# A change to a kernel

A Trainium2 kernel in raw Bass. Each change is traced through the code before it is run; then its result is given, and at the end why.

## The inputs

From the reference program:

~~~python
kernel_name = 'mk_seq_postln_d1_jaxref_r8_8682ca'
_drawn_inputs = setup_inputs
def setup_inputs(seed: int=0):
    np.random.seed(seed)
    _w = jnp.asarray
    def _L0_attn_setup():
        import jax, jax.numpy as jnp
        import numpy as np
        import math
        B, T, E = (1, 256, 128)
        H = 16
        D = E // H
        L = 64
        key = jax.random.key(seed)
        ks = jax.random.split(key, 7)
        s = lambda fan: 1.0 / math.sqrt(fan)
        return {'hidden_states': jax.random.normal(ks[0], (B, T, E), dtype=jnp.float32), 'Wq': jax.random.normal(ks[1], (E, E), dtype=jnp.float32) * s(E), 'Wk_down': jax.random.normal(ks[2], (L, E), dtype=jnp.float32) * s(E), 'Wv_down': jax.random.normal(ks[3], (L, E), dtype=jnp.float32) * s(E), 'q_to_latent': jax.random.normal(ks[4], (H, D, L), dtype=jnp.float32) * s(D), 'v_up': jax.random.normal(ks[5], (H, L, D), dtype=jnp.float32) * s(L), 'Wout': jax.random.normal(ks[6], (E, E), dtype=jnp.float32) * s(E)}
    _L0_attn_in = _L0_attn_setup()
    def _L0_ffn_setup():
        import jax, jax.numpy as jnp
        import numpy as np
        B, S, D = (4, 256, 128)
        E, H, TOP_K = (8, 256, 2)
        key = jax.random.key(seed)
        k_x, k_g, k_w1, k_w2, k_w3 = jax.random.split(key, 5)
        s_d = 1.0 / np.sqrt(D)
        s_h = 1.0 / np.sqrt(H)
        return {'x': jax.random.normal(k_x, (B, S, D), dtype=jnp.float32), 'w_gate': jax.random.normal(k_g, (D, E), dtype=jnp.float32) * s_d, 'w1': jax.random.normal(k_w1, (E, D, H), dtype=jnp.float32) * s_d, 'w3': jax.random.normal(k_w3, (E, D, H), dtype=jnp.float32) * s_d, 'w2': jax.random.normal(k_w2, (E, H, D), dtype=jnp.float32) * s_h}
    _L0_ffn_in = _L0_ffn_setup()
    _d = {'L0_attn_hidden_states': _L0_attn_in['hidden_states'], 'L0_attn_Wq': _L0_attn_in['Wq'], 'L0_attn_Wk_down': _L0_attn_in['Wk_down'], 'L0_attn_Wv_down': _L0_attn_in['Wv_down'], 'L0_attn_q_to_latent': _L0_attn_in['q_to_latent'], 'L0_attn_v_up': _L0_attn_in['v_up'], 'L0_attn_Wout': _L0_attn_in['Wout'], 'L0_ffn_w_gate': _L0_ffn_in['w_gate'], 'L0_ffn_w1': _L0_ffn_in['w1'], 'L0_ffn_w3': _L0_ffn_in['w3'], 'L0_ffn_w2': _L0_ffn_in['w2']}
    _x0 = _d['L0_attn_hidden_states']
    _d['L0_attn_hidden_states'] = jax.random.normal(jax.random.fold_in(jax.random.key(seed), 1), (16, 512, 128), dtype=_x0.dtype)
    del _x0
    return _d
def setup_inputs(seed=0):
    import zlib
    import numpy as np
    out = dict(_drawn_inputs(seed))
    spreads = {}
    factors = {}
    for name, (base, spread) in spreads.items():
        noise = np.random.default_rng([zlib.crc32(name.encode()), seed]).standard_normal(out[name].shape)
        drawn = base * np.exp(spread * noise) if base else spread * noise
        out[name] = jnp.asarray(drawn.astype(out[name].dtype))
    for name, factor in factors.items():
        out[name] = (out[name] * factor).astype(out[name].dtype)
    return out
~~~

## The kernel

This version passes the check below. Parts that the changes do not touch are left out, as marked.

~~~python
import concourse.bass as bass
from concourse import mybir
from contextlib import ExitStack
FP32 = mybir.dt.float32
BF16 = mybir.dt.bfloat16
INT32 = mybir.dt.int32
UINT32 = mybir.dt.uint32
ALU = mybir.AluOpType
ACT = mybir.ActivationFunctionType
AX = mybir.AxisListType
P = 128
NEG = -1e30
EPS = 1e-5
PARTS = 3
Q_ROWS = [(0, 0, 3), (3, 1, 2), (5, 2, 1)]
K_ROWS = [(0, 0, 3), (3, 0, 2), (5, 0, 1)]
SLOTS = 6
MAX_ROW = 96
STACK = 3
class Batch:
    def __init__(self, turns, off, count):
        self.turns, self.off, self.count = turns, off, count
        self.num = turns * STACK + off
        self.buf = off % STACK
        self.round = turns + off // STACK
    def plus(self, k):
        return Batch(self.turns, self.off + k, self.count)
    @property
    def exists(self):
        return not isinstance(self.num, int) or 0 <= self.num < self.count
def wait(eng, sem, value):
    if not isinstance(value, int) or value > 0:
        eng.wait_ge(sem, value)
def wait_apart(eng, sem, value, passed):
    if not isinstance(value, int):
        eng.wait_ge(sem, value)
        eng.sem_inc(passed, 1)
    elif value > 0:
        eng.wait_ge(sem, value)
def over_batches(eng, count, step):
    full_from, full_to = 3, count - 2
    turns = (full_to - full_from) // STACK
    for b in range(-2, full_from):
        step(Batch(0, b, count))
    if turns:
        with eng.Fori(0, turns) as i:
            for u in range(STACK):
                step(Batch(i, full_from + u, count))
    for b in range(full_from + turns * STACK, count + 2):
        step(Batch(0, b, count))
def build(nc, hidden, Wq, Wk_down, Wv_down, q_to_latent, v_up, Wout, w_gate, w1, w3, w2, out):
    B, T, E = hidden.shape
    H, D, L = q_to_latent.shape
    TT = T // P
    QUAD = 4
    QUADS = H // QUAD
    HP = QUAD // 2
    EB = 10
    MB = EB // 2
    CT = 32
    SC = float(L) ** -0.5
    X = w_gate.shape[1]
    TOP = 2
    F = w1.shape[2]
    FC = F // P
    TOKENS = B * T
    REGION = TOKENS + P
    ROW = E + 2
    SPARE = X * REGION
    JOBS = -(-(TOP * TOKENS + X * (P - 1)) // P)
    JOBS += JOBS % 2
    NOWHERE = float(4 * TOKENS)
    xs_dram = nc.dram_tensor("expert_rows", (SPARE + P, ROW), FP32, kind="Internal").ap()
    y_dram = nc.dram_tensor("expert_results", (TOP * TOKENS, E), FP32, kind="Internal").ap()
    x1_dram = nc.dram_tensor("x1", (TOKENS, E), FP32, kind="Internal").ap()
    keep = ExitStack()
    base = keep.enter_context(nc.sbuf_tensor("next_row", [P, X], FP32))
    ident = keep.enter_context(nc.sbuf_tensor("ident", [P, P], FP32))
    eps_col = keep.enter_context(nc.sbuf_tensor("eps_col", [P, 1], FP32))
    region0 = keep.enter_context(nc.sbuf_tensor("region0", [P, X], FP32))
    job_x = keep.enter_context(nc.sbuf_tensor("job_x", [1, JOBS], INT32))
    job_row = keep.enter_context(nc.sbuf_tensor("job_row", [1, JOBS], INT32))
    probs = keep.enter_context(nc.sbuf_tensor("probs", [P, 2, EB, T], FP32))
# ... lines 84 to 86 left out
    with ctx:
        def sb(name, shape, dt=FP32):
            return ctx.enter_context(nc.sbuf_tensor(name, shape, dt))
        def ps(name, shape, dt=FP32):
            return ctx.enter_context(nc.psum_tensor(name, shape, dt))
        def sem(name):
            return ctx.enter_context(nc.semaphore(name))
        def sems(name, n):
            return [sem(f"{name}{i}") for i in range(n)]
        def dram(name, shape, dt=FP32):
            return nc.dram_tensor(name, shape, dt, kind="Internal").ap()
# ... lines 98 to 112 left out
        woutT = sb("woutT", [P, E])
        x_in = sb("x_in", [P, STACK, TT, E])
        x_res = sb("x_res", [P, STACK, TT, E])
        xT = sb("xT", [P, T])
        qk_parts = [sb("q_parts", [P, PARTS, T], BF16), sb("k_parts", [P, PARTS, T], BF16)]
        qk_rest = [sb("q_rest", [P, T]), sb("k_rest", [P, T])]
        q_stack = [sb(f"q_stack{i}", [P, H, T], BF16) for i in range(STACK)]
        k_stack = [sb(f"k_stack{i}", [P, H, T], BF16) for i in range(STACK)]
        v_aug = sb("v_aug", [P, STACK, TT * H * 2 * D + CT - 2 * D])
        part_max = sb("part_max", [P, QUADS * HP, 5, 4])
        row_max = sb("row_max", [P, H, TT])
# ... lines 124 to 138 left out
        before = sb("before", [P, P], BF16)
# ... lines 140 to 170 left out
        padding = sb("padding", [P, ROW])
        values_flat = v_aug[0:1].rearrange("p s n -> p (s n)")
        probs_flat = probs[0:1, 1].rearrange("p k t -> p (k t)")
        past_end, inside, first = [a.rearrange("p (j x) -> p j x", x=X) for a in (
# ... lines 175 to 182 left out
        s_wt = sem("weight_product_done")
        s_wc = sem("weight_copied")
        s_zero = sems("stacks_cleared", STACK)
        s_vones = sem("v_ones_made")
        s_xin = sems("x_in_loaded", STACK)
        s_xres = sems("x_res_loaded", STACK)
        s_xt = sem("x_transposed")
        s_xtc = sem("xT_copied")
        s_proj = sem("q_or_k_projected")
# ... lines 192 to 234 left out
        s_rr = sem("ranks_read")
        s_ro = sem("row_step")
        s_im = sem("image_doubled")
        s_rows = sem("rows_made")
        s_sct = sem("rows_scattered")
        s_pl = sem("plan_step")
        s_padi = sem("padding_rows_known")
        s_pad = sem("padding_stored")
        s_ew = sem("expert_weights_loaded")
        WEIGHTS = 8 * 16
        def exps(b, g, k):
            return (b.num * QUADS + g) * EB + k + 1
        def maxes(b, g, k):
            return (b.num * QUADS + g) * MB + k + 1
        TRI = 6
        def quad(b, g):
            return b.num * QUADS + g
        NX = STACK
        x_dram = hidden.rearrange("b (i p) e -> b p i e", p=P)
        x1_v = x1_dram.rearrange("(b i p) e -> b p i e", p=P, i=TT)
        def clear_stacks(eng, i):
            for n, stack in enumerate((q_stack[i], k_stack[i])):
                eng.memset(stack[:].rearrange("p h t -> p (h t)").bitcast(FP32), 0.0).then_inc(s_zero[i], 1)
            eng.wait_ge(s_zero[i], 2)
            eng.memset(k_stack[i][MAX_ROW:P], 1.0).then_inc(s_zero[i], 1)
            eng.wait_ge(s_zero[i], 3)
        block = ctx.enter_context(nc.Block())
        @block.sync
        def _(sp):
            sp.dma_start(wq_nat[:], Wq).then_inc(s_w, 16)
            sp.dma_start(wout_nat[:], Wout).then_inc(s_w, 16)
            sp.dma_start(qtl_nat[:], q_to_latent.rearrange("h d l -> (h d) l")).then_inc(s_w, 16)
            sp.dma_start(wkd[:], Wk_down).then_inc(s_w, 16)
            sp.dma_start(wg[:], w_gate).then_inc(s_w, 16)
            sp.dma_start(wvd[:], Wv_down).then_inc(s_w, 16)
            sp.dma_start(vup[:, 0:H // 2], v_up[0:H // 2].rearrange("h l d -> l h d")).then_inc(s_w, 16)
            sp.dma_start(vup[:, H // 2:H], v_up[H // 2:H].rearrange("h l d -> l h d")).then_inc(s_w, 16)
            def store_parts(b, w):
                sp.wait_ge(s_parts, 2 * b.num + w + 1)
                for p in range(PARTS):
                    sp.dma_start(parts_dram[w][b.buf][p].rearrange("d h t -> h d t"), qk_parts[w][:, p, :])\
                      .then_inc(s_pst[w][b.buf], 16)
            def load_stack(b, w):
                parts, rows, stack = parts_dram[w][b.buf], (Q_ROWS, K_ROWS)[w], (q_stack, k_stack)[w][b.buf]
                sp.wait_ge(s_pst[w][b.buf], PARTS * 16 * (b.round + 1))
                sp.wait_ge(s_zero[b.buf], 3)
                wait(sp, s_sc, exps(b.plus(-STACK), QUADS - 1, EB - 1))
                for first, part, n in rows:
                    dst = stack[first * D:(first + n) * D].rearrange("p h t -> p (h t)")
                    if w == 0:
                        src = parts[part:part + 1].rearrange("o d h t -> o d (h t)").broadcast_to([n, D, H * T])
                    else:
                        src = parts[part:part + n].rearrange("o d h t -> (o d) (h t)")
                    sp.dma_start(dst, src).then_inc(s_stk[b.buf], 16)
            def step(b):
                done, prev, nxt, far = b.plus(-2), b.plus(-1), b.plus(1), b.plus(2)
                if far.exists:
                    wait(sp, s_xt, far.num - STACK + 1)
                    sp.dma_start(x_in[:, far.buf], x_dram[far.num]).then_inc(s_xin[far.buf], 16)
                if prev.exists:
                    sp.dma_start(x_res[:, prev.buf], x_dram[prev.num]).then_inc(s_xres[prev.buf], 16)
                if done.exists:
                    sp.wait_ge(s_x1, done.num + 1)
                    sp.dma_start(x1_v[done.num], image[:, :, 0, 0:E]).then_inc(s_out, 16)
                if far.exists:
                    store_parts(far, 0)
                if prev.exists:
                    sp.wait_ge(s_oc, quad(prev, QUADS - 1) + 1)
                    dst = heads_dram[prev.buf].rearrange("(g q) r t -> q r g t", q=QUAD)
                    for q in range(QUAD):
                        sp.dma_start(dst[q], heads_out[CT * q:CT * q + D + 1]).then_inc(s_hd[prev.buf], 16)
                if far.exists:
                    load_stack(far, 0)
                if prev.exists:
                    sp.wait_ge(s_hd[prev.buf], QUAD * 16 * (prev.round + 1))
                    wait(sp, s_ht, prev.num)
                    sp.dma_start(denom[:], heads_dram[prev.buf][:, D, :].rearrange("h (c t) -> h c t", c=D))\
                      .then_inc(s_nd[prev.buf], 16)
                    sp.dma_start(numer[:], heads_dram[prev.buf][:, 0:D, :]).then_inc(s_nd[prev.buf], 16)
                if far.exists:
                    store_parts(far, 1)
                    load_stack(far, 1)
                if prev.exists:
                    sp.wait_ge(s_rd, prev.num + 1)
                    sp.dma_start(recip_dram[prev.buf].rearrange("h (c t) -> h c t", c=D), rden[:])\
                      .then_inc(s_rst[prev.buf], 16)
                    sp.wait_ge(s_rst[prev.buf], 16 * (prev.round + 1))
                    sp.dma_start(rden_all[:],
                                 recip_dram[prev.buf].rearrange("h (o t) -> h o t", o=1).broadcast_to([H, D, T]))\
                      .then_inc(s_rl[prev.buf], 16)
                if nxt.exists:
                    sp.wait_ge(s_nmp, nxt.num + 1)
                    for p in range(PARTS):
                        sp.dma_start(q_stack[nxt.buf][MAX_ROW + p:MAX_ROW + p + 1].rearrange("o h (i t) -> o (h i) t", i=TT),
                                     max_parts[:, p, :]).then_inc(s_nmd[nxt.buf], 16)
            over_batches(sp, B, step)
            sp.wait_ge(s_pv, QUADS * B)
# ... lines 332 to 344 left out
        def _(pool):
# ... lines 346 to 349 left out
                               pattern=[[-1, P]], channel_multiplier=1).then_inc(s_const, 1)
            pool.affine_select(out=ahead[:], in_=ahead[:], compare_op=ALU.is_ge, fill=NEG, base=0,
                               pattern=[[0, 2], [-1, P]], channel_multiplier=1).then_inc(s_const, 1)
            pool.wait_ge(s_const, 4)
            pool.tensor_copy(ident_bf[:], ident[:]).then_inc(s_const, 1)
            pool.memset(eps_col[:], EPS).then_inc(s_const, 1)
            pool.memset(ones_bf[:], 1.0).then_inc(s_const, 1)
            pool.memset(tmp_f[:], 1.0).then_inc(s_const, 1)
            pool.iota(iota_i[:], pattern=[[1, X]], base=0, channel_multiplier=0).then_inc(s_const, 1)
            pool.iota(dest_i[:], pattern=[[P, TT], [TOKENS, TOP]], base=0, channel_multiplier=1).then_inc(s_const, 1)
            pool.wait_ge(s_const, 10)
            pool.affine_select(out=tmp_f[:], in_=tmp_f[:], compare_op=ALU.is_gt, fill=0.0, base=0,
                               pattern=[[1, P]], channel_multiplier=-1).then_inc(s_const, 1)
            pool.wait_ge(s_const, 11)
            pool.tensor_copy(before[:], tmp_f[:]).then_inc(s_const, 1)
            pool.iota(iota_ji[:], pattern=[[1, JOBS]], base=0, channel_multiplier=0).then_inc(s_const, 1)
            pool.memset(ones_x[:], 1.0).then_inc(s_const, 1)
            pool.memset(padding[:], 0.0).then_inc(s_const, 1)
            pool.wait_ge(s_const, 15)
            pool.memset(padding[:, E + 1:E + 2], NOWHERE).then_inc(s_const, 1)
            for i in range(STACK):
                pool.memset(v_aug[:, i], 1.0).then_inc(s_vones, 1)
            for i in range(1, STACK):
                clear_stacks(pool, i)
            def step(b):
                prev, far, done = b.plus(-1), b.plus(2), b.plus(-2)
                def clear_future(g, pr):
                    k, pt = 5 * pr, probs[:, g % 2]
                    full = pt[:, k:k + 2, 0:P]
                    wait_apart(pool, s_exp, exps(b, g, k + 1), s_passed_pool)
                    pool.affine_select(out=full, in_=full, compare_op=ALU.is_ge, fill=0.0, base=0,
                                       pattern=[[0, 2], [1, P]], channel_multiplier=-1).then_inc(s_tri, 1)
                    odd = pt[:, k + 2:k + 4, 0:2 * P].rearrange("p e (i t) -> p e i t", i=2)
                    wait_apart(pool, s_exp, exps(b, g, k + 3), s_passed_pool)
                    pool.affine_select(out=odd, in_=odd, compare_op=ALU.is_ge, fill=0.0, base=0,
                                       pattern=[[0, 2], [0, 2], [1, P]], channel_multiplier=-1).then_inc(s_tri, 1)
                    both = pt[:, k + 4, :].rearrange("p (e t) -> p e t", e=2)[:, :, 0:P]
                    wait_apart(pool, s_exp, exps(b, g, k + 4), s_passed_pool)
                    pool.affine_select(out=both, in_=both, compare_op=ALU.is_ge, fill=0.0, base=0,
                                       pattern=[[0, 2], [1, P]], channel_multiplier=-1).then_inc(s_tri, 1)
                def last_part(w):
                    wait_apart(pool, s_mid, 2 * far.num + w + 1, s_passed_pool)
                    pool.tensor_tensor(qk_parts[w][:, 2, :], qk_rest[w][:], qk_parts[w][:, 1, :], ALU.subtract)\
                        .then_inc(s_parts, 1)
                def scatter(tiles):
                    wait_apart(pool, s_rows, done.num + 1, s_passed_pool)
                    wait_apart(pool, s_im, done.num + 1, s_passed_pool)
                    for i in tiles:
                        for j in range(TOP):
                            pool.indirect_dma_start(
                                out=xs_dram, out_offset=bass.IndirectOffsetOnAxis(ap=row_i[:, i, j:j + 1], axis=0),
                                in_=image[:, i, j, :], in_offset=None).then_inc(s_sct, 16)
                for g in range(QUADS):
                    for pr in range(HP):
                        if b.exists:
                            clear_future(g, pr)
                        if (g, pr) in ((0, 1), (1, 0)) and far.exists:
                            last_part(g)
                        if (g, pr) == (1, 1) and done.exists:
                            wait_apart(pool, s_x1, done.num + 1, s_passed_pool)
                            pool.tensor_copy(image[:, :, 1, 0:E], image[:, :, 0, 0:E]).then_inc(s_im, 1)
                        if (g, pr) == (2, 1) and prev.exists:
                            wait_apart(pool, s_rl[prev.buf], 16 * (prev.round + 1), s_passed_pool)
                            wait_apart(pool, s_nd[prev.buf], 2 * 16 * (prev.round + 1), s_passed_pool)
                            wait_apart(pool, s_op, prev.num, s_passed_pool)
                            pool.tensor_tensor(headsT[:], numer[:], rden_all[:], ALU.mult).then_inc(s_ht, 1)
                        if g == 3 and done.exists:
                            scatter(range(TT // HP * pr, TT // HP * (pr + 1)))
            over_batches(pool, B, step)
            pool.wait_ge(s_sct, TT * TOP * 16 * B)
        @block.tensor
        def _(pe):
            pe.wait_ge(s_w, WEIGHTS)
            pe.wait_ge(s_const, 3)
            pe.transpose(misc[:, 0:P], wq_nat[:], ident[:]).then_inc(s_wt, 1)
            pe.transpose(misc[:, P:2 * P], wout_nat[:], ident[:]).then_inc(s_wt, 1)
            pe.transpose(misc[0:L, 2 * P:3 * P], qtl_nat[:], ident[:]).then_inc(s_wt, 1)
            pe.wait_ge(s_wc, 3)
            pe.matmul(misc[:, 0:P], wkd[:], qtlT[:], start=True, stop=True).then_inc(s_wt, 1)
            pe.matmul(misc[:, P:2 * P], wvd[:], vup[:].rearrange("l h d -> l (h d)"), start=True, stop=True)\
              .then_inc(s_wt, 1)
            pe.wait_ge(s_wc, 5)
            pe.wait_ge(s_wc, 5)
            def score_unit(b, g, k):
                n = exps(b, g, k)
                if k == 0 and g == 0:
                    pe.wait_ge(s_nmd[b.buf], PARTS * 16 * (b.round + 1))
                wait(pe, s_exp, n - 2)
                bank, kk, pr = score[:, k % 2], k % 5, k // 5
                ks, qs = k_stack[b.buf], q_stack[b.buf]
                R = MAX_ROW + PARTS
                def mm(c0, j, h, start):
                    return pe.matmul(bank[:, c0:c0 + T - P * j], ks[0:R, h, P * j:P * j + P], qs[0:R, h, P * j:T],
                                     start=start, stop=True, skip_group_check=True)
                h0 = QUAD * g + 2 * pr
                if kk < 2:
                    last = mm(0, 0, h0 + kk, True)
                elif kk < 4:
                    mm(0, 3, h0 + kk - 2, True)
                    last = mm(P, 1, h0 + kk - 2, False)
                else:
                    mm(0, 2, h0, True)
                    last = mm(2 * P, 2, h0 + 1, False)
                last.then_inc(s_sc, 1)
            def max_bank(b, g, k):
# ... lines 455 to 459 left out
                bank, kk, pr = maxs[:, (g * MB + k // 2) % 2, k % 2], k % 5, k // 5
                ks, qs = k_stack[b.buf], q_stack[b.buf]
                def mm(c0, i, h, start):
                    pe.matmul(bank[:, c0:c0 + P * (i + 1)], qs[0:MAX_ROW, h, P * i:P * i + P],
                              ks[0:MAX_ROW, h, 0:P * (i + 1)], start=start, stop=False, skip_group_check=True)
                def mask(cols, n):
                    return pe.matmul(cols, ident_bf[:], ahead[:, 0:n], start=False, stop=True, skip_group_check=True)
# ... lines 467 to 480 left out
            def attend(b, g, j):
# ... lines 482 to 487 left out
                for q in range(QUAD):
# ... lines 489 to 496 left out
                    else:
                        src = pt[:, 5 * pr + 2 + e, 0:P]
                    last = pe.matmul(attn[CT * q:CT * (q + 1), P * j:T], v_aug[:, b.buf, v0:v0 + CT], src,
                                     start=j == 0, stop=j == TT - 1)
                if j == TT - 1:
                    last.then_inc(s_pv, 1)
            def small(b, g, k):
                prev, nxt, far = b.plus(-1), b.plus(1), b.plus(2)
                done = b.plus(-2)
                if (g, k) == (0, 0) and far.exists:
                    pe.wait_ge(s_xin[far.buf], 16 * (far.round + 1))
                    wait(pe, s_vc, far.num)
                    wait(pe, s_nmr, b.num + 1)
                    wait(pe, s_rr, done.num)
                    wait(pe, s_res, done.num + 1)
                    for i in range(TT):
                        last = pe.transpose(misc[:, P * i:P * i + P], x_in[:, far.buf, i, :], ident[:])
                    last.then_inc(s_xt, 1)
                if (g, k) in ((0, 3), (0, 7)) and far.exists:
                    w = int(k == 7)
                    if w == 0:
                        pe.wait_ge(s_xtc, far.num + 1)
# ... lines 519 to 533 left out
                    last.then_inc(s_x1t, 1)
                if (g, k) == (1, 9) and done.exists:
                    pe.wait_ge(s_x1tc, done.num + 1)
                    for i in range(TT):
                        last = pe.matmul(misc[:, X * i:X * i + X], x1T[:, P * i:P * i + P], wg[:], start=True, stop=True)
                    last.then_inc(s_lg, 1)
                if (g, k) == (2, 7) and done.exists:
                    pe.wait_ge(s_oh, done.num + 1)
                    n = 0
                    for j in range(TOP):
                        ch = chosen_bf[:, :, j, :]
                        pe.matmul(misc[:, 0:TT * X].rearrange("p (i x) -> p i x", i=TT), before[:], ch, start=j == 0, stop=False,
                                  skip_group_check=True)
                        for s in range(1, TT):
                            pe.matmul(misc[:, s * X:TT * X].rearrange("p (i x) -> p i x", x=X), ones_bf[:], ch[:, 0:TT - s],
                                      start=False, stop=False, skip_group_check=True)
                        for i in range(TT):
                            last = pe.matmul(misc[:, TT * X:TT * X + X], ones_bf[:], ch[:, i], start=False, stop=True,
                                             skip_group_check=True)
                    last.then_inc(s_rk, 1)
                if (g, k) == (3, 2) and nxt.exists:
                    pe.wait_ge(s_rm, nxt.num + 1)
                    if far.exists:
                        pe.wait_ge(s_vc, far.num + 1)
                    wait(pe, s_rr, done.num + 1)
                    wait_apart(pe, s_res, prev.num, s_passed_pe)
                    pe.transpose(misc[0:H * TT, 0:P], row_max[:].rearrange("p h i -> p (h i)"), ident[:]).then_inc(s_nmt, 1)
                if (g, k) == (3, 6) and prev.exists:
                    if nxt.exists:
                        pe.wait_ge(s_nmr, nxt.num + 1)
                    wait(pe, s_rr, done.num + 1)
                    wait(pe, s_res, prev.num)
                    pe.wait_ge(s_ht, prev.num + 1)
                    for i in range(TT):
                        last = pe.matmul(misc[:, P * i:P * i + P], headsT[:, P * i:P * i + P], woutT[:], start=True, stop=True)
                    last.then_inc(s_op, 1)
            def step(b):
                for g in range(QUADS):
                    mb, mg = (b.plus(1), g + 1) if g + 1 < QUADS else (b.plus(2), 0)
                    pb, pg = (b, g - 1) if g else (b.plus(-1), QUADS - 1)
                    for k in range(EB):
                        if b.exists:
                            score_unit(b, g, k)
                        small(b, g, k)
                        if mb.exists:
                            max_bank(mb, mg, k)
                        if pb.exists and k % 2 and k > 1:
                            attend(pb, pg, k // 2 - 1)
            over_batches(pe, B, step)
        @block.scalar
        def _(act):
            act.preload_act_table_set("natural_log_exp_and_others")
            def step(b):
                prev, nxt, far, done = b.plus(-1), b.plus(1), b.plus(2), b.plus(-2)
                for g in range(QUADS):
                    ob, og = (b, g - 2) if g >= 2 else (b.plus(-1), g + QUADS - 2)
                    for k in range(EB):
                        if b.exists:
                            if k == 0:
                                wait(act, s_pv, quad(b, g) - 1)
                            act.wait_ge(s_sc, exps(b, g, k))
                            act.activation(probs[:, g % 2, k, :], score[:, k % 2], ACT.Exp).then_inc(s_exp, 1)
                        if (g, k) == (0, 1) and far.exists:
                            act.wait_ge(s_xt, far.num + 1)
                            wait(act, s_v, far.num)
                            act.activation(xT[:], misc[:], ACT.Copy).then_inc(s_xtc, 1)
                        if (g, k) in ((0, 7), (1, 1)) and far.exists:
                            w = g
                            act.wait_ge(s_rest, 2 * far.num + w + 1)
                            act.activation(qk_parts[w][:, 1, :], qk_rest[w][:], ACT.Copy).then_inc(s_mid, 1)
                        if (g, k) in ((0, 4), (0, 8)) and far.exists:
                            w = int(k == 8)
                            act.wait_ge(s_proj, 2 * far.num + w + 1)
                            before = far.plus(-1)
                            wait(act, s_pst[w][before.buf], PARTS * 16 * (before.round + 1))
                            act.activation(qk_parts[w][:, 0, :], misc[:], ACT.Copy).then_inc(s_hi, 1)
                        if ob.exists and k == 1 and og % 2 == 0:
                            act.wait_ge(s_pv, quad(ob, og) + 1)
                            if og == 0:
                                before = ob.plus(-1)
                                wait(act, s_hd[before.buf], QUAD * 16 * (before.round + 1))
                            act.activation(heads_out[:, og], attn[:], ACT.Copy).then_inc(s_oc, 1)
                        if (g, k) == (3, 3) and nxt.exists:
                            act.wait_ge(s_nmt, nxt.num + 1)
                            wait(act, s_nmd[b.buf], PARTS * 16 * (b.round + 1))
                            act.activation(max_parts[:, 0, :], misc[0:H * TT, 0:P], ACT.Copy, scale=-1.0).then_inc(s_nm0, 1)
                        if (g, k) == (1, 6) and done.exists:
                            act.wait_ge(s_x1t, done.num + 1)
                            act.activation(x1T[:], misc[:], ACT.Copy).then_inc(s_x1tc, 1)
                        if (g, k) == (2, 6) and done.exists:
                            act.wait_ge(s_gap, done.num + 1)
                            act.activation(odds[:], gap[:], ACT.Exp).then_inc(s_odds, 1)
                        if (g, k) == (0, 2) and done.exists:
                            act.wait_ge(s_st, 2 * (done.num + 1))
                            act.activation(log_var[:], mean_var[:, :, 1], ACT.Ln, bias=eps_col[:]).then_inc(s_ln, 1)
                            act.wait_ge(s_ln, done.num + 1)
                            act.activation(rstd[:], log_var[:], ACT.Exp, scale=-0.5).then_inc(s_rs, 1)
            act.wait_ge(s_const, 6)
            over_batches(act, B, step)
        @block.vector
        def _(dve):
            clear_stacks(dve, 0)
            for n, (dst, src, scale) in enumerate([
                (wqT[:], misc[:, 0:P], SC), (woutT[:], misc[:, P:2 * P], 1.0), (qtlT[:], misc[0:L, 2 * P:3 * P], 1.0),
                (wkT[:], misc[:, 0:P], 1.0), (wvT[:], misc[:, P:2 * P], 1.0),
            ]):
                dve.wait_ge(s_wt, 3 if n < 3 else 5)
                dve.tensor_scalar_mul(dst, src, scale).then_inc(s_wc, 1)
            dve.wait_ge(s_const, 12)
            dve.tensor_copy(iota_x[:], iota_i[:]).then_inc(s_ch, 1)
            dve.tensor_copy(dest[:].rearrange("p i j -> p (i j)"), dest_i[:]).then_inc(s_ch, 1)
            dve.wait_ge(s_ch, 2)
            dve.tensor_scalar_mul(region0[:], iota_x[:], float(REGION)).then_inc(s_ch, 1)
            dve.tensor_scalar_mul(base[:], iota_x[:], float(REGION)).then_inc(s_ch, 1)
            CHOICE, PLACE = 4, 8
            def choose(b):
                n = 4 + CHOICE * b.num
                dve.wait_ge(s_lg, b.num + 1)
                dve.tensor_copy(logits[:].rearrange("p i x -> p (i x)"), misc[:, 0:TT * X]).then_inc(s_ch, 1)
                wait_apart(dve, s_ch, n + 1, s_passed_dve)
                for i in range(TT):
                    last = dve.max(top[:, i], logits[:, i])
                last.then_inc(s_ch, 1)
                dve.wait_ge(s_ch, n + 2)
                dve.tensor_tensor(gap[:], top[:, :, 1], top[:, :, 0], ALU.subtract).then_inc(s_gap, 1)
                for i in range(TT):
                    last = dve.max_index(top_at[:, i], top[:, i], logits[:, i])
                last.then_inc(s_ch, 1)
                dve.wait_ge(s_ch, n + 3)
                dve.tensor_copy(top_f[:], top_at[:, :, 0:TOP]).then_inc(s_ch, 1)
                dve.wait_ge(s_ch, n + 4)
                dve.tensor_tensor(chosen_bf[:].rearrange("p i j x -> p (i j) x"),
                                  iota_x[:].rearrange("p (o x) -> p o x", o=1).to_broadcast([P, TT * TOP, X]),
                                  top_f[:].rearrange("p i (j o) -> p (i j) o", o=1).to_broadcast([P, TT * TOP, X]),
                                  ALU.is_equal).then_inc(s_oh, 1)
# ... lines 669 to 692 left out
            def max_unit(b, g, m):
                dve.wait_ge(s_msc, maxes(b, g, m))
                flat = part_max[:].rearrange("p a k i -> p (a k i)")
                first = (g * MB + m) * 8
                if m == 0 and g == 0:
                    wait(dve, s_rm, b.num)
                dve.tensor_reduce(flat[:, first:first + 8],
                                  maxs[:, (g * MB + m) % 2].rearrange("p c (i t) -> p (c i) t", t=P), AX.X, ALU.max)\
                   .then_inc(s_mx, 1)
            def step(b):
                prev, nxt, far, done = b.plus(-1), b.plus(1), b.plus(2), b.plus(-2)
                for g in range(QUADS):
                    mb, mg = (b.plus(1), g + 1) if g + 1 < QUADS else (b.plus(2), 0)
                    ob, og = (b, g - 2) if g >= 2 else (b.plus(-1), g + QUADS - 2)
                    for m in range(MB):
                        if mb.exists:
                            max_unit(mb, mg, m)
                        if ob.exists and m == 0 and og % 2 == 1:
                            dve.wait_ge(s_pv, quad(ob, og) + 1)
                            dve.tensor_copy(heads_out[:, og], attn[:]).then_inc(s_oc, 1)
                        if (g, m) in ((0, 2), (0, 4)) and far.exists:
                            w = int(m == 4)
                            dve.wait_ge(s_hi, 2 * far.num + w + 1)
                            dve.tensor_tensor(qk_rest[w][:], misc[:], qk_parts[w][:, 0, :], ALU.subtract).then_inc(s_rest, 1)
                        if (g, m) == (1, 1) and far.exists:
                            dve.wait_ge(s_v, far.num + 1)
                            dve.wait_ge(s_vones, far.buf + 1)
                            wait(dve, s_pv, quad(far.plus(-STACK), QUADS - 1) + 1)
                            v_rows = v_aug[:, far.buf, 0:TT * H * 2 * D].rearrange("p (n d) -> p n d", d=2 * D)
                            dve.tensor_copy(v_rows[:, :, 0:D], misc[:].rearrange("p (n d) -> p n d", d=D))\
                               .then_inc(s_vc, 1)
                        if (g, m) == (2, 1) and done.exists:
                            choose(done)
                        if (g, m) == (2, 4) and done.exists:
                            place(done)
                        if (g, m) == (1, 4) and prev.exists:
                            dve.wait_ge(s_nd[prev.buf], 2 * 16 * (prev.round + 1))
                            dve.reciprocal(rden[:], denom[:]).then_inc(s_rd, 1)
                        if (g, m) == (3, 4) and prev.exists:
                            dve.wait_ge(s_op, prev.num + 1)
                            dve.wait_ge(s_xres[prev.buf], 16 * (prev.round + 1))
                            resid = x_res[:, prev.buf]
                            dve.tensor_tensor(resid.rearrange("p i e -> p (i e)"), misc[:],
                                              resid.rearrange("p i e -> p (i e)"), ALU.add).then_inc(s_res, 1)
                            dve.wait_ge(s_res, prev.num + 1)
                            for i in range(TT):
                                last = dve.bn_stats(stats[:, i], resid[:, i])
                            last.then_inc(s_st, 1)
                            wait_apart(dve, s_st, 2 * prev.num + 1, s_passed_dve)
                            for i in range(TT):
                                last = dve.bn_aggr(mean_var[:, i], stats[:, i])
                            last.then_inc(s_st, 1)
                        if (g, m) == (0, 3) and done.exists:
                            dve.wait_ge(s_rs, done.num + 1)
# ... lines 747 to 751 left out
                            last.then_inc(s_x1, 1)
                        if (g, m) == (3, 2) and nxt.exists:
                            dve.wait_ge(s_nm0, nxt.num + 1)
                            dve.scalar_tensor_tensor(out=max_rest[:], in0=misc[0:H * TT, 0:P], scalar=-1.0,
                                                     in1=max_parts[:, 0, :], op0=ALU.mult, op1=ALU.subtract).then_inc(s_nmr, 1)
                            dve.wait_ge(s_nmr, nxt.num + 1)
                            dve.tensor_copy(max_parts[:, 1, :], max_rest[:]).then_inc(s_nm1, 1)
                            dve.wait_ge(s_nm1, nxt.num + 1)
                            dve.tensor_tensor(max_parts[:, 2, :], max_rest[:], max_parts[:, 1, :], ALU.subtract)\
                               .then_inc(s_nmp, 1)
                    if g == 2 and nxt.exists:
                        pm = part_max[:]
                        dve.wait_ge(s_mx, maxes(nxt, QUADS - 1, MB - 1))
                        wait(dve, s_nmt, nxt.num)
                        rm = row_max[:].rearrange("p (a e) i -> p a e i", e=2)
                        dve.tensor_reduce(rm[:, :, :, 3], pm[:, :, 0:2, :], AX.X, ALU.max)
# ... lines 768 to 772 left out
            def link(ins):
                done[0] += 1
                ins.then_inc(s_pl, 1)
                dve.wait_ge(s_pl, done[0])
            def along(ap):
                return ap.rearrange("p (o x) -> p o x", o=1).to_broadcast([1, JOBS, X])
            def across(ap):
                return ap.rearrange("p (j o) -> p j o", o=1).to_broadcast([1, JOBS, X])
# ... lines 781 to 808 left out
def experts(nc, B, T, E, X, F, ROW, SPARE, JOBS, xs_dram, y_dram, x1_dram, out,
            job_x, job_row, w13, w2s, ident, eps_col):
    TT = T // P
    TOP = 2
    FC = F // P
    TOKENS = B * T
    XR = 8
    YR = 8
    TR = 4
    AHEAD = 2
    ctx = ExitStack()
    with ctx:
        def sb(name, shape, dt=FP32):
            return ctx.enter_context(nc.sbuf_tensor(name, shape, dt))
        def ps(name, shape, dt=FP32):
            return ctx.enter_context(nc.psum_tensor(name, shape, dt))
        def sem(name):
            return ctx.enter_context(nc.semaphore(name))
        def sems(name, n):
            return [sem(f"{name}{i}") for i in range(n)]
# ... lines 829 to 835 left out
        RB = 4
        NB = 8
# ... lines 838 to 852 left out
        s_x = sems("rows_loaded", XR)
        s_xt = sem("rows_transposed")
        s_xc = sem("rowsT_copied")
        s_h = sem("hidden_ready")
# ... lines 857 to 877 left out
        o_v = out.rearrange("b (i p) e -> b p i e", p=P)
        def over_jobs(eng, step, lead, lag):
            lo, hi = 2 * XR, JOBS - XR
            for n in range(-lead, lo):
                step(n, n % XR)
            with eng.Fori(0, (hi - lo) // XR) as i:
                for u in range(XR):
                    step(i * XR + lo + u, u)
            for n in range(lo + (hi - lo) // XR * XR, JOBS + lag):
                step(n, n % XR)
        def is_job(n):
            return not isinstance(n, int) or 0 <= n < JOBS
        block = ctx.enter_context(nc.Block())
        @block.sync
        def _(sp):
            def step(n, u):
                if is_job(n):
                    wait(sp, s_yc, n - XR + 1)
                    row = sp.value_load(job_row[0:1, bass.ds(n, 1)], min_val=0, max_val=SPARE)
                    sp.dma_start(rows[:, u, :], xs_dram[bass.ds(row, P), :]).then_inc(s_x[u], 16)
                if isinstance(n, int) and n < 2 * XR:
                    for b in range(n, B, 2 * XR):
                        sp.dma_start(xa[:, b], x_v[b]).then_inc(s_xa, 16)
            over_jobs(sp, step, 0, 0)
            for u in range(YR):
                sp.wait_ge(s_sc[u], 16 * len(range(u, JOBS, YR)))
            for b in range(B):
                wait(sp, s_a1, b - NB + 1)
                for j in range(TOP):
                    sp.dma_start(ya[:, b % NB, j], y_v[j, b]).then_inc(s_l[b % NB], 16)
            for b in range(B):
                sp.wait_ge(s_f, b + 1)
                sp.dma_start(o_v[b], fin[:, b % RB]).then_inc(s_o[b % RB], 16)
            for u in range(RB):
                sp.wait_ge(s_o[u], 16 * len(range(u, B, RB)))
        @block.gpsimd
        def _(pool):
            def step(n, u):
                if is_job(n):
                    wait_apart(pool, s_yc, n + 1, s_passed_pool)
                    wait_apart(pool, s_to, n + 1, s_passed_pool)
                    pool.indirect_dma_start(out=y_dram, out_offset=bass.IndirectOffsetOnAxis(ap=res_to[:, u:u + 1], axis=0),
                                            in_=res[:, u, :], in_offset=None, bounds_check=TOP * TOKENS - 1,
                                            oob_is_err=False).then_inc(s_sc[u], 16)
            over_jobs(pool, step, 0, 0)
            for b in range(B):
                pool.wait_ge(s_l[b % NB], TOP * 16 * (b // NB + 1))
                wait(pool, s_a2, b - RB + 1)
                pool.tensor_tensor(yy[:, b % RB], ya[:, b % NB, 0], ya[:, b % NB, 1], ALU.add).then_inc(s_a1, 1)
        @block.tensor
        def _(pe):
            loaded = {}
            def expert_of(n, u, k):
                if not isinstance(n, int) and u == 0 and k == 0:
                    loaded.clear()
                key = n + k if isinstance(n, int) else ("turn", u + k)
                if key not in loaded:
                    loaded[key] = pe.value_load(job_x[0:1, bass.ds(n + k, 1)], min_val=0, max_val=X - 1)
                return loaded[key]
            def step(n, u):
                v = u % 2
                ahead, back, back2 = n + AHEAD, n - 1, n - 2
                if is_job(ahead):
                    a = (u + AHEAD) % XR
                    pe.wait_ge(s_x[a], rounds(ahead, a))
                    wait(pe, s_xc, ahead - 1)
                    pe.transpose(psX[:, a % 2, 0:P], rows[:, a, 0:E], ident[:]).then_inc(s_xt, 1)
                if is_job(n):
                    x = expert_of(n, u, 0)
                    pe.wait_ge(s_xc, n + 1)
                    wait(pe, s_m, n - 1)
                    pe.matmul(psH[:, v, :], rowsT[:, u % TR, :], w13[:, bass.ds(x, 1), :].rearrange("p o f -> p (o f)"),
                              start=True, stop=True).then_inc(s_h, 1)
                if is_job(back2):
                    x2 = expert_of(n, u, -2)
                if is_job(n + 1) and (isinstance(n, int) or u + 1 < XR):
                    expert_of(n, u, 1)
                if is_job(back):
                    pe.wait_ge(s_m, back + 1)
                    wait(pe, s_hc, back - 1)
                    for c in range(FC):
                        last = pe.transpose(psT[:, 1 - v, P * c:P * c + P], hid[:, 1 - v, P * c:P * c + P], ident[:])
                    last.then_inc(s_ht, 1)
                if is_job(back2):
                    pe.wait_ge(s_hc, back2 + 1)
                    wait(pe, s_yc, back2 - 1)
                    for c in range(FC):
                        last = pe.matmul(psY[:, v, 0:E], hidT[:, v, c, :], w2s[:, bass.ds(x2, 1), c, :].rearrange("p o e -> p (o e)"),
                                         start=c == 0, stop=c == FC - 1)
                    last.then_inc(s_y, 1)
            def rounds(n, u):
                if isinstance(n, int):
                    return 16 * (n // XR + 1)
                return (n - (u % XR)) * (16 // XR) + 16
            over_jobs(pe, step, AHEAD, 2)
        @block.scalar
        def _(act):
            act.preload_act_table(ACT.Silu)
            def step(n, u):
                v = u % 2
                ahead, back2 = n + AHEAD, n - 2
                if is_job(ahead):
                    a = (u + AHEAD) % XR
                    act.wait_ge(s_xt, ahead + 1)
                    wait(act, s_h, ahead - TR + 1)
                    act.activation(rowsT[:, a % TR, :], psX[:, a % 2, 0:P], ACT.Copy).then_inc(s_xc, 1)
                if is_job(n):
                    act.wait_ge(s_h, n + 1)
                    wait(act, s_m, n - 1)
                    act.activation(gate[:, v, :], psH[:, v, 0:F], ACT.Silu).then_inc(s_g, 1)
                if is_job(back2):
                    w = (u - 2) % YR
                    act.wait_ge(s_y, back2 + 1)
                    if not isinstance(back2, int) or back2 >= YR:
                        act.wait_ge(s_sc[w], rounds(back2, w) - 16)
                    act.activation(res[:, w, :], psY[:, v, 0:E], ACT.Copy, scale=rows[:, w, E:E + 1]).then_inc(s_yc, 1)
            def rounds(n, u):
                if isinstance(n, int):
                    return 16 * (n // YR + 1)
                return (n - (u % YR)) * (16 // YR) + 16
            over_jobs(act, step, AHEAD, 2)
            act.preload_act_table_set("natural_log_exp_and_others")
            def scale(b):
                act.wait_ge(s_mv, b + 1)
                act.activation(log_var[:, b % RB], mean_var[:, b % RB, :, 1], ACT.Ln, bias=eps_col[:]).then_inc(s_lg, 1)
                act.wait_ge(s_lg, b + 1)
                act.activation(rstd[:, b % RB], log_var[:, b % RB], ACT.Exp, scale=-0.5).then_inc(s_rs, 1)
            def normalize(b):
                act.wait_ge(s_sh, b + 1)
                if b >= RB:
                    act.wait_ge(s_o[b % RB], 16 * (b // RB))
                for i in range(TT):
                    last = act.activation(fin[:, b % RB, i], tot[:, b % RB, i], ACT.Identity, bias=shift[:, b % RB, i:i + 1],
                                          scale=rstd[:, b % RB, i:i + 1])
                last.then_inc(s_f, 1)
            for b in range(B):
                scale(b)
                if b:
                    normalize(b - 1)
            normalize(B - 1)
        @block.vector
        def _(dve):
            def step(n, u):
                v = u % 2
                back = n - 1
                if is_job(n):
                    w = u % YR
                    if not isinstance(n, int) or n >= YR:
                        dve.wait_ge(s_sc[w], rounds(n, w) - 16)
                    dve.wait_ge(s_h, n + 1)
                    dve.tensor_copy(res_to[:, w:w + 1], rows[:, u, E + 1:E + 2]).then_inc(s_to, 1)
                    dve.wait_ge(s_g, n + 1)
                    wait(dve, s_ht, n - 1)
                    dve.tensor_tensor(hid[:, v, :], gate[:, v, :], psH[:, v, F:2 * F], ALU.mult).then_inc(s_m, 1)
                if is_job(back):
                    dve.wait_ge(s_ht, back + 1)
                    wait(dve, s_y, back - 1)
                    dve.tensor_copy(hidT[:, 1 - v].rearrange("p c t -> p (c t)"), psT[:, 1 - v, 0:F]).then_inc(s_hc, 1)
            def rounds(n, u):
                if isinstance(n, int):
                    return 16 * (n // YR + 1)
                return (n - (u % YR)) * (16 // YR) + 16
            over_jobs(dve, step, 0, 1)
            def total(b):
                dve.wait_ge(s_a1, b + 1)
                wait(dve, s_f, b - RB + 1)
                dve.tensor_tensor(tot[:, b % RB], xa[:, b], yy[:, b % RB], ALU.add).then_inc(s_a2, 1)
                dve.wait_ge(s_a2, b + 1)
                for i in range(TT):
                    last = dve.bn_stats(stats[:, i], tot[:, b % RB, i])
                last.then_inc(s_st, 1)
                dve.wait_ge(s_st, b + 1)
                for i in range(TT):
                    last = dve.bn_aggr(mean_var[:, b % RB, i], stats[:, i])
                last.then_inc(s_mv, 1)
            def shift_of(b):
                dve.wait_ge(s_rs, b + 1)
                dve.scalar_tensor_tensor(out=shift[:, b % RB], in0=mean_var[:, b % RB, :, 0], scalar=-1.0, in1=rstd[:, b % RB],
                                         op0=ALU.mult, op1=ALU.mult).then_inc(s_sh, 1)
            dve.wait_ge(s_xa, 16 * B)
            for b in range(B):
                total(b)
                if b:
                    shift_of(b - 1)
            shift_of(B - 1)
_INS = ["L0_attn_hidden_states", "L0_attn_Wq", "L0_attn_Wk_down", "L0_attn_Wv_down", "L0_attn_q_to_latent",
        "L0_attn_v_up", "L0_attn_Wout", "L0_ffn_w_gate", "L0_ffn_w1", "L0_ffn_w3", "L0_ffn_w2"]
def kernel(**inputs):
# ... lines 1066 to 1070 left out
    for name in _INS:
        a = _np.ascontiguousarray(inputs[name])
        arrays[f"in_{name}_dram"] = a
        args.append(nc.dram_tensor(f"in_{name}_dram", a.shape, mybir.dt.from_np(a.dtype), kind="ExternalInput").ap())
    shape = inputs[_INS[0]].shape
    out = nc.dram_tensor("out_dram", shape, FP32, kind="ExternalOutput").ap()
# ... lines 1077 to 1080 left out
~~~

## The check

Each version is built for the chip and then run in the instruction-level simulator with its race detector on. The run must end, and the outputs must be finite and agree with the reference within bounds. A version can fail by a data race, a semaphore race, a deadlock, NaN or inf, wrong values, a read of memory that it has not written, or a refusal by the build. The simulator fills memory that was never written with NaN and refuses most reads of bytes that still belong to an earlier tile. The race detector takes semaphore waits and drains, with what follows from them, as order. Queue order serves between TensorE's matmuls and transposes, except in the row-tile case below; on another engine it does not order a compute instruction's write after an earlier compute instruction's read, whatever the distance. It also counts as data races, when nothing orders them, two engines on one PSUM bank and 32-partition quadrant, reads included; two matmuls from different row tiles of one tiling mode into one bank and quadrant; and two Pool instructions in which different Q7 cores both read or both write the same 16 partitions, the cores being counted from each operand's start partition. A wait on an engine's compute instruction covers its earlier compute instructions. Most reads of SBUF or PSUM bytes last written under another tensor's name are refused, padding included.

## Change 1, to the kernel above

~~~diff
--- before.py
+++ after.py
@@ -38,7 +38,7 @@
     elif value > 0:
         eng.wait_ge(sem, value)
 def over_batches(eng, count, step):
-    full_from, full_to = 3, count - 2
+    full_from, full_to = 3, count - 3
     turns = (full_to - full_from) // STACK
     for b in range(-2, full_from):
         step(Batch(0, b, count))
@@ -252,15 +252,16 @@
         NX = STACK
         x_dram = hidden.rearrange("b (i p) e -> b p i e", p=P)
         x1_v = x1_dram.rearrange("(b i p) e -> b p i e", p=P, i=TT)
+        BF16_ONES = 1.0 + 0x3F80 / 2 ** 23
         def clear_stacks(eng, i):
-            for n, stack in enumerate((q_stack[i], k_stack[i])):
-                eng.memset(stack[:].rearrange("p h t -> p (h t)").bitcast(FP32), 0.0).then_inc(s_zero[i], 1)
-            eng.wait_ge(s_zero[i], 2)
-            eng.memset(k_stack[i][MAX_ROW:P], 1.0).then_inc(s_zero[i], 1)
-            eng.wait_ge(s_zero[i], 3)
+            low = SLOTS * D // 32 * 32
+            for stack in (q_stack[i], k_stack[i]):
+                eng.memset(stack[low:MAX_ROW].rearrange("p h t -> p (h t)").bitcast(FP32), 0.0).then_inc(s_zero[i], 1)
+            eng.memset(k_stack[i][MAX_ROW:P].rearrange("p h t -> p (h t)").bitcast(FP32), BF16_ONES).then_inc(s_zero[i], 1)
         block = ctx.enter_context(nc.Block())
         @block.sync
         def _(sp):
+            sp.dma_start(x_in[:, 0], x_dram[0]).then_inc(s_xin[0], 16)
             sp.dma_start(wq_nat[:], Wq).then_inc(s_w, 16)
             sp.dma_start(wout_nat[:], Wout).then_inc(s_w, 16)
             sp.dma_start(qtl_nat[:], q_to_latent.rearrange("h d l -> (h d) l")).then_inc(s_w, 16)
@@ -288,9 +289,10 @@
                     sp.dma_start(dst, src).then_inc(s_stk[b.buf], 16)
             def step(b):
                 done, prev, nxt, far = b.plus(-2), b.plus(-1), b.plus(1), b.plus(2)
-                if far.exists:
-                    wait(sp, s_xt, far.num - STACK + 1)
-                    sp.dma_start(x_in[:, far.buf], x_dram[far.num]).then_inc(s_xin[far.buf], 16)
+                coming = b.plus(3)
+                if coming.exists:
+                    wait(sp, s_xt, coming.num - STACK + 1)
+                    sp.dma_start(x_in[:, coming.buf], x_dram[coming.num]).then_inc(s_xin[coming.buf], 16)
                 if prev.exists:
                     sp.dma_start(x_res[:, prev.buf], x_dram[prev.num]).then_inc(s_xres[prev.buf], 16)
                 if done.exists:
@@ -367,12 +369,11 @@
             pool.memset(padding[:], 0.0).then_inc(s_const, 1)
             pool.wait_ge(s_const, 15)
             pool.memset(padding[:, E + 1:E + 2], NOWHERE).then_inc(s_const, 1)
-            for i in range(STACK):
-                pool.memset(v_aug[:, i], 1.0).then_inc(s_vones, 1)
-            for i in range(1, STACK):
-                clear_stacks(pool, i)
+            clear_stacks(pool, 0)
             def step(b):
                 prev, far, done = b.plus(-1), b.plus(2), b.plus(-2)
+                if isinstance(b.num, int) and 0 < far.num < STACK:
+                    clear_stacks(pool, far.num)
                 def clear_future(g, pr):
                     k, pt = 5 * pr, probs[:, g % 2]
                     full = pt[:, k:k + 2, 0:P]
@@ -428,7 +429,6 @@
             pe.matmul(misc[:, 0:P], wkd[:], qtlT[:], start=True, stop=True).then_inc(s_wt, 1)
             pe.matmul(misc[:, P:2 * P], wvd[:], vup[:].rearrange("l h d -> l (h d)"), start=True, stop=True)\
               .then_inc(s_wt, 1)
-            pe.wait_ge(s_wc, 5)
             pe.wait_ge(s_wc, 5)
             def score_unit(b, g, k):
                 n = exps(b, g, k)
@@ -551,7 +551,7 @@
                             last = pe.matmul(misc[:, TT * X:TT * X + X], ones_bf[:], ch[:, i], start=False, stop=True,
                                              skip_group_check=True)
                     last.then_inc(s_rk, 1)
-                if (g, k) == (3, 2) and nxt.exists:
+                if (g, k) == (3, 3) and nxt.exists:
                     pe.wait_ge(s_rm, nxt.num + 1)
                     if far.exists:
                         pe.wait_ge(s_vc, far.num + 1)
@@ -632,7 +632,8 @@
             over_batches(act, B, step)
         @block.vector
         def _(dve):
-            clear_stacks(dve, 0)
+            for i in range(STACK):
+                dve.memset(v_aug[:, i], 1.0).then_inc(s_vones, 1)
             for n, (dst, src, scale) in enumerate([
                 (wqT[:], misc[:, 0:P], SC), (woutT[:], misc[:, P:2 * P], 1.0), (qtlT[:], misc[0:L, 2 * P:3 * P], 1.0),
                 (wkT[:], misc[:, 0:P], 1.0), (wvT[:], misc[:, P:2 * P], 1.0),
@@ -723,7 +724,7 @@
                                .then_inc(s_vc, 1)
                         if (g, m) == (2, 1) and done.exists:
                             choose(done)
-                        if (g, m) == (2, 4) and done.exists:
+                        if (g, m) == (3, 0) and done.exists:
                             place(done)
                         if (g, m) == (1, 4) and prev.exists:
                             dve.wait_ge(s_nd[prev.buf], 2 * 16 * (prev.round + 1))
~~~

### Trace

1. Hunks in order.
- `over_batches`: `full_to` goes from count-2 to count-3.
- `clear_stacks`: partitions [low:96] of both stacks are zeroed as FP32, k_stack [96:128] is filled with `BF16_ONES`, and both waits on `s_zero[i]` are gone.
- sync: `x_in[:, 0]` is loaded first, and the others as `coming` = b+3 on `s_xin`, behind `s_xt`.
- gpsimd: the `v_aug` memsets leave. `clear_stacks(pool, 0)` stands before the loop, and stacks 1 and 2 are cleared at the head of the steps with far = 1 and 2.
- tensor: one of two `s_wc >= 5` waits goes, and the `row_max` transpose into `misc` moves from (3,2) to (3,3).
- vector: `v_aug` memsets come in, `clear_stacks(dve, 0)` goes, and `place` moves from (2,4) to (3,0).

2. Does the loop split still fit B = 16? Old turns are (14-3)//3 = 3 and new turns are (13-3)//3 = 3. The loop covers batches 3..11 and the tail 12..17. The largest `coming` inside the loop is 14, below 16; in the tail, step 12 loads 15 and steps from 13 load nothing. The split is sound.

3. Can the earlier load overwrite `x_in` while it is read? At step b, `coming.buf` equals b's slot, and SP waits for `s_xt >= coming.num - STACK + 1`, that is b+1. PE transposes batch b in step b-2 and that increment brings `s_xt` to b+1. For b=0, batch 3 goes to slot 0 after `s_xt >= 1`. In the loop at b=6, batch 9 waits for 7. The last, batch 15 at b=12, waits for 13. The slot has been read each time.

4. `s_xin` counts: slot 0 gets 16 from the new first DMA. Batch 3's DMA is issued only after the transpose of batch 0, which waited for 16, so two loads of one slot never share the count in flight. Batches 1 and 2 come at b=-2 and b=-1. Every batch is loaded once.

5. Contents of the stacks. SLOTS*D = 48, so low = 48//32*32 = 32. The DMAs of `load_stack` fill rows 0-23, 24-39 and 40-47, and rows 48-95 keep zero. Rows 32-47 are zeroed and then loaded, behind `sp.wait_ge(s_zero[b.buf], 3)`. PE reads q rows 0:99; 96..98 come from the `max_parts` DMAs. Rows 99 and up of q are unwritten, and `qs[0:R...]` with R=99 does not reach them. No unwritten read appears.

6. Is the constant two bf16 ones? 1.0 is 0x3F800000, and 0x3F80 units of 2^-23 give 0x3F803F80. Both halves are 0x3F80, bf16 1.0. The value is exact in fp32, and 4096 bf16 per partition make 2048 words.

7. Do the removed waits protect bytes? The k zero fill covers 32..95 and the ones 96..127, so the two are disjoint, and a wait for 3 needs all three increments. No byte is written twice within `clear_stacks`.

8. Do they protect anything else on Pool? The check counts two unordered Pool instructions as a race when different Q7 cores both write the same 16 partitions, with cores counted from each operand's start. Since it counts reads against reads too, it is about partitions, not shared bytes. Just before `clear_stacks(pool, 0)` stands `pool.memset(padding[:, E + 1:E + 2], NOWHERE)`, an operand starting at partition 0: partitions 32-47 belong to its core 2. The next instruction is `eng.memset(stack[low:MAX_ROW]...)`, starting at 32: core 0 takes partitions 32-47. The last wait before them is `s_const >= 15`, which the padding column's own increment (the 16th) is not part of. The Trainium skill's GPSIMD page says that consecutive Pool instructions are no barrier between Q7 cores. Nothing orders this pair.

9. The pair on the other side: the memset of k_stack[96:128] has core 0 on 96-111. After it Pool reaches `last_part(0)` in step -2, a full-height `tensor_tensor` whose core 6 writes 96-111. Its only wait is `s_mid >= 1`, fed by ACT from `s_rest`, `s_hi`, `s_proj` and `s_xt`; no link of that chain as printed depends on `s_zero[0]`. The old code ended `clear_stacks` with `eng.wait_ge(s_zero[i], 3)`, which closed this for the [96:128] memset.

10. The same shape recurs at steps -1 and 0: `last_part(1)` of the step before writes `qk_parts[1][:, 2, :]` from partition 0, then `clear_stacks(pool, far.num)` starts at 32 with no wait on `s_parts`. This is a second place of the same fault.

11. Does the build object to 64 partitions starting at 32? Start 32 is a quadrant boundary, but the Trainium skill does not say whether the count is limited there. That stays a smaller doubt.

12. `v_aug` on DVE: `dve.wait_ge(s_vones, far.buf + 1)` still stands before the `v_rows` copy, and the increments now come from earlier DVE instructions. The ones columns reach PE through `s_vc` at the latest, as a wait covers earlier instructions; `attend`'s waits are partly left out.

13. The dropped `s_wc` wait repeats the line above it and removes no order.

14. Can the moved `place` and transpose lock up? DVE at (3,0) needs the max banks of PE k=0,1 and the ranks from PE (2,7), all earlier than PE (3,3). PE (3,3) then waits for `s_rm` and, for `misc`, `s_rr`. ACT waits for `s_nmt` at its own (3,3), after exp 3, and DVE waits for `s_nm0` at m=2. PE's score k=3 needs only exp 1. No cycle shows; the body of `place` is partly left out.

15. Forecast: the data movement, the constants and the counts hold, and no cycle is seen. The first fault expected is the unordered Pool pair at start-up, padding memset (start 0) against stack memset (start 32), which different Q7 cores write in partitions 32-47. It is present on every schedule. A build refusal of the 32..95 span is possible but rests on no stated rule, so a data race ranks first.

Verdict before the run: it fails with a data race (chance of passing: 12 in 100).

### Result

The version was refused by the build.

~~~text
AssertionError: Memset output 0 (q_stack0) accesses 64 partitions starting at partition 32; an SBUF/PSUM operand of a non-DMA instruction must start at partition 0 (up to 128 partitions), 64 (up to 64) or 32 or 96 (up to 32)
  line 1078, in kernel: build(nc, *args, out)
  line 346, in build: @block.gpsimd
  line 372, in _: clear_stacks(pool, 0)
  line 259, in clear_stacks: eng.memset(stack[low:MAX_ROW].rearrange("p h t -> p (h t)").bitcast(FP32), 0.0).then_inc(s_zero[i], 1)
~~~

## Trying a fix

The build refuses the first `q_stack0` memset: `low = SLOTS * D // 32 * 32` is 6*8//32*32 = 32, so `stack[low:MAX_ROW]` spans 64 partitions from 32, where 32 are allowed. Step 11 only doubted this. Clearing from partition 0 gives a legal 96 and adds no memset; `load_stack` overwrites rows 0-47 after its wait. Start 0 also aligns the zero fills' Q7 cores with full-height instructions. The refusal hides what remains of steps 8 to 10: the ones fill starts at 96, so core 0 writes 96-111, as core 6 does in the padding memset and `last_part`. Order is needed before it (`s_const` at 16; `s_parts` at 2 and 4) and after it (`s_zero[i]` at 3).

~~~diff
--- before.py
+++ after.py
@@ -255,8 +255,8 @@
         BF16_ONES = 1.0 + 0x3F80 / 2 ** 23
         def clear_stacks(eng, i):
-            low = SLOTS * D // 32 * 32
             for stack in (q_stack[i], k_stack[i]):
-                eng.memset(stack[low:MAX_ROW].rearrange("p h t -> p (h t)").bitcast(FP32), 0.0).then_inc(s_zero[i], 1)
+                eng.memset(stack[0:MAX_ROW].rearrange("p h t -> p (h t)").bitcast(FP32), 0.0).then_inc(s_zero[i], 1)
             eng.memset(k_stack[i][MAX_ROW:P].rearrange("p h t -> p (h t)").bitcast(FP32), BF16_ONES).then_inc(s_zero[i], 1)
+            eng.wait_ge(s_zero[i], 3)
         block = ctx.enter_context(nc.Block())
         @block.sync
@@ -370,8 +370,10 @@
             pool.wait_ge(s_const, 15)
             pool.memset(padding[:, E + 1:E + 2], NOWHERE).then_inc(s_const, 1)
+            pool.wait_ge(s_const, 16)
             clear_stacks(pool, 0)
             def step(b):
                 prev, far, done = b.plus(-1), b.plus(2), b.plus(-2)
                 if isinstance(b.num, int) and 0 < far.num < STACK:
+                    pool.wait_ge(s_parts, 2 * far.num)
                     clear_stacks(pool, far.num)
                 def clear_future(g, pr):
~~~

The fills become 96 partitions from 0 and 32 from 96, both legal. The three waits order each ones fill against full-height Pool writes on both sides. Every count comes from earlier Pool instructions, so no cycle arises: 16 constants, two parts per earlier batch, three fills; the 16 rests partly on left-out lines. The remaining risk is a second fault in the moved `place` or transpose, whose surroundings are partly left out. Passing is likelier than not. Chance of passing: 83 in 100.

The patched version passed the check.

The run confirms that the build accepts both spans and that the waits lead to no deadlock; the patched version was not run on a chip. The patch cures the fault. It gives up the narrower zero fill, and lets the zero fills wait for earlier Pool work though only the ones fill needs that order. No run tested a wait alone, and one wait for `s_zero[i]` at 2 before the ones fill would also cover it. The count of 16 rests partly on left-out lines.

## Why change 1 failed

The rule is the message's own: the start partition of a non-DMA operand bounds its span. Before the change the zero fills took `stack[:]`, all 128 partitions from start 0, which is allowed. The old waits for `s_zero[i]` at 2 and at 3 had no part in the refusal; the wait at 2 kept the ones fill behind the zero fill of the same bytes, and for stacks 1 and 2, which Pool cleared, the two ordered the ones fill after all earlier Pool work and before all later Pool work. Stack 0 was cleared on the vector engine.

On a chip. The build refuses this version, so no program exists and nothing reaches a chip.

The trace in hindsight. Step 11 went wrong. It noted that 32 is a quadrant boundary and left the span as "a smaller doubt". Step 5 had already computed `low` = 32, and `MAX_ROW = 96` is printed, so start and span were both known. The start was judged and the span for that start was not. Step 6 also miscounts the row: `setup_inputs` replaces the hidden states by (16, 512, 128), so T is 512 and `H * T` is 8192 bf16 per partition, which make 4096 words, not 4096 and 2048; the constant is unaffected.

Steps 8 to 10 describe a Pool hazard that the build never reached, so no run showed it. In the patched version step 8's pair becomes start 0 against start 0, the same core on each 16 partitions, and so do the zero fills of step 10. The ones fill still starts at 96; the waits on `s_const` and `s_parts` order it after earlier Pool work, and the wait for `s_zero[i]` at 3 closes the place in step 9. Step 15 ranked a data race above a fault that stops the build first.

To carry over. When a change narrows the partition range of a compute operand, work out the start and the count and test them together: start 0 allows 128, 64 allows 64, 32 and 96 allow 32. Do this before any reasoning about order, since a refused build never runs.
